# A change to a kernel

A Trainium2 kernel in Tile for eight cores. Each change is traced through the code before it is run; then its result is given, and at the end why.

## The inputs

From the reference program:

~~~python
kernel_name = 'mk_adj_resnorm_d2_adj_r2_2b12ed'
_drawn_inputs = setup_float32
def setup_float32(seed: int=0):
    np.random.seed(seed)
    _w = jnp.asarray
    def _rec_inputs():
        import jax
        import jax.numpy as jnp
        _gk = jax.random.key(0)
        x = -0.000929 + 1 * jax.random.normal(jax.random.fold_in(_gk, 1), (2048, 128), jnp.float32)
        _w = (1.0 + jnp.arange(2048, dtype=jnp.float32)) ** (-0.5)
        _w = _w / _w.mean()
        _pij = jnp.clip(0.000976562 * _w[:, None] * _w[None, :], 0.0, 1.0)
        _a = jax.random.uniform(jax.random.fold_in(_gk, 2), (2048, 2048)) < _pij
        _a = jnp.logical_or(_a, jnp.eye(2048, dtype=bool))
        _af = _a.astype(jnp.float32)
        _af = _af * jax.random.uniform(jax.random.fold_in(_gk, 3), (2048, 2048), jnp.float32, 0.05, 1)
        adj = _af
        return (x, adj)
    x, adj = _rec_inputs()
    def _L0_gnn_setup():
        import jax, jax.numpy as jnp
        import numpy as np
        N = 4096
        D = 128
        key = jax.random.key(0)
        kx, ka, kw1, kw2 = jax.random.split(key, 4)
        x = jax.random.normal(kx, (N, D), dtype=jnp.float32)
        A = jax.random.uniform(ka, (N, N), dtype=jnp.float32)
        s = 0.05
        W1 = jax.random.normal(kw1, (D, D), dtype=jnp.float32) * s
        b1 = jnp.zeros((D,), dtype=jnp.float32)
        W2 = jax.random.normal(kw2, (D, D), dtype=jnp.float32) * s
        b2 = jnp.zeros((D,), dtype=jnp.float32)
        return {'x': x, 'A': A, 'W1': W1, 'b1': b1, 'W2': W2, 'b2': b2}
    _L0_gnn_all = _L0_gnn_setup()
    _L0_gnn_in = {k: v for k, v in _L0_gnn_all.items() if k in ('W1', 'b1', 'W2', 'b2')}
    del _L0_gnn_all
    def _L1_gnn_setup():
        import jax, jax.numpy as jnp
        import numpy as np
        N = 4096
        F_IN = 128
        FILTERS = 128
        EDGE_PROB = 0.004
        key = jax.random.key(0)
        k_x, k_a, k_w1, k_w2, k_w3 = jax.random.split(key, 5)
        x = jax.random.normal(k_x, (N, F_IN), dtype=jnp.float32)
        A = (jax.random.uniform(k_a, (N, N)) < EDGE_PROB).astype(jnp.float32)
        scale = 1.0 / np.sqrt(F_IN)
        W1 = jax.random.normal(k_w1, (F_IN, FILTERS), dtype=jnp.float32) * scale
        W2 = jax.random.normal(k_w2, (F_IN, FILTERS), dtype=jnp.float32) * scale
        W3 = jax.random.normal(k_w3, (F_IN, FILTERS), dtype=jnp.float32) * scale
        return {'x': x, 'A': A, 'W1': W1, 'W2': W2, 'W3': W3}
    _L1_gnn_all = _L1_gnn_setup()
    _L1_gnn_in = {k: v for k, v in _L1_gnn_all.items() if k in ('W1', 'W2', 'W3')}
    del _L1_gnn_all
    return {'x': x, 'adj': adj, 'L0_gnn_W1': _L0_gnn_in['W1'], 'L0_gnn_b1': _L0_gnn_in['b1'], 'L0_gnn_W2': _L0_gnn_in['W2'], 'L0_gnn_b2': _L0_gnn_in['b2'], 'L1_gnn_W1': _L1_gnn_in['W1'], 'L1_gnn_W2': _L1_gnn_in['W2'], 'L1_gnn_W3': _L1_gnn_in['W3']}
def setup_float32(seed=0):
    import zlib
    import numpy as np
    out = dict(_drawn_inputs(seed))
    spreads = {'L0_gnn_b1': (0.0, 0.1), 'L0_gnn_b2': (0.0, 0.1)}
    factors = {}
    for name, (base, spread) in spreads.items():
        noise = np.random.default_rng([zlib.crc32(name.encode()), seed]).standard_normal(out[name].shape)
        drawn = base * np.exp(spread * noise) if base else spread * noise
        out[name] = jnp.asarray(drawn.astype(out[name].dtype))
    for name, factor in factors.items():
        out[name] = (out[name] * factor).astype(out[name].dtype)
    return out
def setup_inputs():
    return {k: jnp.asarray(v).astype(jnp.bfloat16) for k, v in setup_float32(0).items()}
~~~

## The kernel

This version passes the check below.

~~~python
import concourse.bass as bass
from concourse import mybir
from concourse.masks import make_identity
BF = mybir.dt.bfloat16
F32 = mybir.dt.float32
ACT = mybir.ActivationFunctionType
ALU = mybir.AluOpType
ENG = mybir.EngineType
GROUPS = [list(range(8))]
P = 128
F = 128
H = 64
def input_shard_spec():
    return {"adj": (("core_a", "core_b", "hbm"), None)}
def kernel(tc, ins, outs):
    nc = tc.nc
    x, adj, out = ins["x"], ins["adj"], outs[0]
    a_src = adj[:, :].rearrange("(p t) j -> t p j", t=2)
    x_src = x[:, :].rearrange("(r p t) f -> p r (t f)", r=8, t=2)
    o_dst = out[:, :].rearrange("(p v h m t) f -> m h p v (t f)", v=2, h=2, m=2, t=2)
    with (
        tc.sbuf_pool(name="const", bufs=1) as cp,
        tc.sbuf_pool(name="work", bufs=1) as wp,
        tc.psum_pool(name="ptr", bufs=2) as ptr,
        tc.psum_pool(name="pmm", bufs=1) as pmm,
    ):
        every = {}
        mine = {}
        for t in range(2):
            every["h", t] = wp.tile([P, 8, F], BF, name=f"ev_h{t}")
            for n in ("h", "o"):
                mine[n, t] = wp.tile([P, F], BF, name=f"mi_{n}{t}")
            for h in range(2):
                every["o", t, h] = wp.tile([P, 2, 2, F], BF, name=f"ev_o{t}{h}")
            for n in ("u", "t", "v"):
                for h in range(2):
                    every[n, t, h] = wp.tile([P, 8, H], BF, name=f"ev_{n}{t}{h}")
                    mine[n, t, h] = wp.tile([P, H], BF, name=f"mi_{n}{t}{h}")
        with tc.manual_schedule(engines={ENG.PE, ENG.DVE, ENG.Activation, ENG.SP, ENG.Pool}):
            sem, comm = {}, {}
            blocks = []
            def leave():
                blocks.pop().__exit__(None, None, None)
            def enter(stream, *keys):
                if blocks:
                    leave()
                shared = [every[k][:] for k in keys]
                blocks.append(tc.collective(replica_groups=GROUPS, shared_outs=shared, sems=len(keys), stream=stream))
                comm["cur"] = cc = blocks[-1].__enter__()
                for k, one in zip(keys, cc.sems):
                    sem[k], comm[k] = one, cc
            def wait_entry():
                comm["cur"].wait_entry_barrier(synchronizes=[])
            def quarters(n):
                return [(n, t, h) for h in range(2) for t in range(2)]
            enter(0, ("h", 0), ("h", 1), *quarters("u"))
            junk = cp.tile([P, 512], BF, name="junk")
            nc.vector.memset(junk[:], 0.0)
            eps_y = cp.tile([P, 1], F32, name="eps_y")
            nc.vector.memset(eps_y[:], 1e-5)
            eps_9 = cp.tile([P, 1], F32, name="eps_9")
            nc.vector.memset(eps_9[:], 9e-5)
            jact = cp.tile([P, 1], F32, name="jact")
            bank_no = [0]
            def bank(i, name, cols=F):
                bank_no[0] += 1
                return pmm.tile([P, cols], F32, name=f"{name}_{bank_no[0]}", tag=f"bank{i}")
            def warm(n, cols=128, i=5):
                jps = bank(i, "jps", cols)
                for _ in range(n):
                    nc.tensor.matmul(jps[:], junk[:, :P], junk[:, :cols], start=True, stop=True)
            xs = cp.tile([P, 16, F], BF, name="xs")
            anat = {t: cp.tile([P, 2048], BF, name=f"anat{t}") for t in range(2)}
            w = {n: cp.tile([F, F], BF, name=f"w{n}") for n in (1, 2)}
            e0 = cp.tile([P, P], BF, name="e0")
            nc.vector.memset(e0[:], 0.0)
            nc.vector.memset(e0[0:1, :], 1.0)
            brow = {n: cp.tile([P, F], BF, name=f"brow{n}") for n in (1, 2)}
            for n in (1, 2):
                nc.vector.memset(brow[n][:], 0.0)
            wl = cp.tile([P, 3, F], BF, name="wl")
            xown = cp.tile([P, 2, F], BF, name="xown")
            nc.scalar.activation(jact[:], eps_y[:], ACT.Abs_reciprocal_sqrt)
            def load_a(t, lo, hi):
                nc.sync.dma_start(out=anat[t][:, lo * 512:hi * 512], in_=a_src[t, :, lo * 512:hi * 512])
            def load_x(lo, hi):
                nc.sync.dma_start(out=xs[:, 2 * lo:2 * hi, :].rearrange("p (r t) f -> p r (t f)", t=2), in_=x_src[:, lo:hi, :])
            load_a(0, 0, 1)
            load_x(0, 4)
            load_a(0, 1, 2)
            load_a(0, 2, 4)
            load_x(4, 8)
            load_a(1, 0, 2)
            load_a(1, 2, 3)
            nc.sync.dma_start(out=w[1][:], in_=ins["L0_gnn_W1"][:, :])
            load_a(1, 3, 4)
            nc.sync.dma_start(out=w[2][:], in_=ins["L0_gnn_W2"][:, :])
            for i in range(2):
                nc.sync.dma_start(out=wl[:, i, :], in_=ins[f"L1_gnn_W{3 - i}"][:, :])
            ident = cp.tile([P, P], BF, name="ident")
            make_identity(nc, ident[:])
            for n in (1, 2):
                nc.gpsimd.dma_start(out=brow[n][0:1, :], in_=ins[f"L0_gnn_b{n}"][:].unsqueeze(0))
            own = bass.ds(nc.gpsimd.partition_id(), 1)
            nc.gpsimd.tensor_copy(xown[:], xs[:].rearrange("p (r t) f -> p r t f", t=2)[:, own, :, :].squeeze(1))
            nc.gpsimd.dma_start(out=wl[:, 2, :], in_=ins["L1_gnn_W1"][:, :])
            wc = cp.tile([P, 4, F], BF, name="wc")
            cmat = wc[:, 0, :]
            nc.vector.tensor_scalar_add(cmat, ident[:], -1.0 / F)
            spread = cp.tile([P, 2, 2, P], BF, name="spread")
            nc.vector.memset(spread[:], 0.0)
            for m in range(2):
                for t in range(2):
                    src = ident[:].rearrange("p (u m) -> p m u", m=2)[:, m]
                    nc.vector.tensor_scalar_mul(spread[:, m, t, t * H:(t + 1) * H], src, 3.0)
            warm(4, 512)
            at = cp.tile([P, 16, 2, P], BF, name="at")
            turn = [0]
            def transposes(t, lo, hi, eng, own_bank=None):
                i = turn[0] % 4
                turn[0] += 1
                pool, tag = (ptr, "pt") if i % 2 == 0 else (pmm, f"bank{4 + i // 2}")
                if own_bank is not None:
                    pool, tag = pmm, f"bank{own_bank}"
                pt = pool.tile([P, hi - lo, P], BF, name=f"pt{turn[0]}", tag=tag)
                for b in range(lo, hi):
                    blk = anat[t][:].rearrange("p (r j c) -> p r c j", r=8, c=2)[:, b // 2, b % 2, :]
                    nc.tensor.transpose(pt[:, b - lo, :], blk, ident[:])
                dst = at[:, lo:hi, t, :]
                (nc.vector.tensor_copy if eng == "v" else nc.scalar.copy)(dst, pt[:])
            acc = {}
            def part(t, lo, hi):
                for b in range(lo, hi):
                    nc.tensor.matmul(acc[t][:], xs[:, b, :], at[:, b, t, :], start=b == 0, stop=b == 15)
            def part2(t, c):
                for r in range(8):
                    nc.tensor.matmul(acc[t][:], every["h", c][:, r, :], at[:, 2 * r + c, t, :], start=False, stop=c == 1 and r == 7)
            def to_sb(eng, src, name):
                d = wp.tile([P, F], BF, name=name)
                (nc.vector.tensor_copy if eng == "v" else nc.scalar.copy)(d[:], src)
                return d
            def send(*key):
                cc = comm[key]
                inc = cc.remote_dma_broadcast_einops(every[key][:], mine[key][:], remote_sem=sem[key], repeat="R p f -> S p R f")
                cc.wait_inc(sem[key], inc, acquire=[every[key][:]])
            def send_out(m, h):
                key = ("o", m, h)
                cc, inc = comm[key], 0
                for t in range(2):
                    inc += cc.remote_dma_broadcast_einops(
                        every[key][:, :, t, :], mine["o", m][t * H + h:(t + 1) * H:2, :], remote_sem=sem[key],
                        repeat="R (i v) f -> S (R i) v f", sizes={"v": 2},
                    )
                cc.wait_inc(sem[key], inc, acquire=[every[key][:]])
            def bias(dst, n):
                nc.tensor.matmul(dst, brow[n][:], e0[:, :dst.shape[-1]], start=True, stop=False)
            def relu(eng, src, name):
                d = wp.tile([P, P], BF, name=name)
                if eng == "v":
                    nc.vector.tensor_scalar_max(d[:], src, 0.0)
                else:
                    nc.scalar.activation(d[:], src, ACT.Relu)
                return d
            for t in range(2):
                acc[t] = bank(t, "acc")
            def three(lhs, i, out):
                ps = bank(i, "wps", 3 * F)
                for j in range(3):
                    nc.tensor.matmul(ps[:, j * F:(j + 1) * F], lhs[:, j, :], cmat, start=True, stop=True)
                nc.scalar.copy(out, ps[:].rearrange("p (j f) -> p j f", j=3))
            cwT = cp.tile([P, 3, F], BF, name="cwT")
            xT = cp.tile([P, 2, P], BF, name="xT")
            transposes(0, 0, 4, "v")
            warm(3, i=0)
            hp0 = bank(2, "hp")
            bias(hp0[:], 1)
            part(0, 0, 4)
            transposes(0, 4, 8, "v")
            transposes(0, 8, 12, "a")
            transposes(0, 12, 16, "v")
            part(0, 4, 8)
            part(0, 8, 16)
            ax0 = to_sb("v", acc[0][:], "ax0")
            transposes(1, 0, 4, "a")
            transposes(1, 4, 8, "v")
            transposes(1, 8, 10, "v")
            transposes(1, 10, 12, "a")
            part(1, 0, 4)
            nc.tensor.matmul(hp0[:], w[1][:], ax0[:], start=False, stop=True)
            hT0 = relu("a", hp0[:], "hT0")
            part(1, 4, 6)
            transposes(1, 12, 14, "v")
            transposes(1, 14, 15, "a")
            transposes(1, 15, 16, "v", 3)
            part(1, 6, 12)
            gp0 = bank(2, "gp")
            nc.tensor.matmul(gp0[:], hT0[:], w[2][:], start=True, stop=True)
            nc.scalar.copy(mine["h", 0][:], gp0[:])
            send("h", 0)
            part(1, 12, 16)
            ax1 = to_sb("v", acc[1][:], "ax1")
            three(wl, 4, cwT[:])
            hp1 = [bank(0, "hp", H), bank(3, "hp", H)]
            for h in range(2):
                bias(hp1[h][:], 1)
            hT1 = wp.tile([P, P], BF, name="hT1")
            for h in range(2):
                nc.tensor.matmul(hp1[h][:], w[1][:], ax1[:, h * H:(h + 1) * H], start=False, stop=True)
            nc.vector.tensor_scalar_max(hT1[:, :H], hp1[0][:], 0.0)
            nc.scalar.activation(hT1[:, H:], hp1[1][:], ACT.Relu)
            gp1 = [bank(1, "gp", H), bank(2, "gp", H)]
            for h in range(2):
                nc.tensor.matmul(gp1[h][:], hT1[:], w[2][:, h * H:(h + 1) * H], start=True, stop=True)
            nc.vector.tensor_copy(mine["h", 1][:, :H], gp1[0][:])
            nc.scalar.copy(mine["h", 1][:, H:], gp1[1][:])
            send("h", 1)
            three(cwT, 5, wc[:, 1:4, :])
            pt = ptr.tile([P, 2, P], BF, name="ptx", tag="pt")
            for t in range(2):
                nc.tensor.transpose(pt[:, t, :], xown[:, t, :], ident[:])
            nc.vector.tensor_copy(xT[:], pt[:])
            for t in range(2):
                acc[t] = bank(t, "acc")
            cen = {t: ptr.tile([P, F], F32, name=f"cen{t}", tag="pt") for t in range(2)}
            up = {t: bank(4 + t, "up") for t in range(2)}
            sp = {t: bank(2 + t, "sp", 2 * F) for t in range(2)}
            def project(dst, lhs, lo, hi, first):
                nc.tensor.matmul(dst[:], lhs, wc[:, lo:hi, :], start=first, stop=not first)
            for t in range(2):
                bias(acc[t][:], 2)
            for t in range(2):
                part2(t, 0)
            project(cen[0], xT[:, 0, :], 0, 1, True)
            part2(0, 1)
            rT0 = relu("v", acc[0][:], "rT0")
            part2(1, 1)
            rT1 = relu("v", acc[1][:], "rT1")
            project(cen[0], rT0[:], 0, 1, False)
            project(cen[1], xT[:, 1, :], 0, 1, True)
            project(up[0], xT[:, 0, :], 1, 2, True)
            project(up[0], rT0[:], 1, 2, False)
            project(up[1], xT[:, 1, :], 1, 2, True)
            project(cen[1], rT1[:], 0, 1, False)
            project(up[1], rT1[:], 1, 2, False)
            for t, rT in ((0, rT0), (1, rT1)):
                project(sp[t], xT[:, t, :], 2, 4, True)
                project(sp[t], rT[:], 2, 4, False)
            warm(14, i=1)
            y = {t: wp.tile([P, F], BF, name=f"y{t}") for t in range(2)}
            side = {t: wp.tile([P, 2, F], F32, name=f"side{t}") for t in range(2)}
            sq = wp.tile([P, F], F32, name="sq")
            ss = {}
            def col(name):
                return wp.tile([P, 1], F32, name=name)
            def squares(name, src):
                a = col(f"ss{name}")
                nc.scalar.activation(sq[:, :src.shape[-1]], src, ACT.Square, accum_out=a[:])
                return a
            def rsqrt(name, a, eps):
                rs = col(f"rs{name}")
                nc.scalar.activation(rs[:], a[:], ACT.Abs_reciprocal_sqrt, scale=1.0 / F, bias=eps[:])
                return rs
            enter(1, *quarters("t"))
            wait_entry()
            rs = {}
            for t in range(2):
                rs[t] = rsqrt(f"y{t}", squares(f"y{t}", cen[t][:]), eps_y)
            for h in range(2):
                for t in range(2):
                    nc.vector.tensor_scalar_mul(mine["u", t, h][:], up[t][:, h * H:(h + 1) * H], rs[t][:])
                    send("u", t, h)
            enter(2, *quarters("v"))
            for t in range(2):
                nc.scalar.mul(y[t][:], cen[t][:], rs[t][:])
            for t in range(2):
                nc.vector.tensor_scalar_mul(side[t][:], sp[t][:].rearrange("p (j f) -> p j f", j=2), rs[t][:])
            zp = {(t, 0): bank(4 + t, "zp", H) for t in range(2)}
            for t in range(2):
                zp[t, 1] = ptr.tile([P, H], F32, name=f"zp{t}", tag="pt")
            def row_tile(b, t):
                return at[:, b, t, :]
            def out_tile(b, m):
                return at[:, b, :, :].rearrange("p t (u m) -> p m (t u)", m=2)[:, m]
            def rows(out_ap, src, t, c, h, start, stop, lhs=row_tile):
                for r in range(8):
                    nc.tensor.matmul(out_ap, lhs(2 * r + c, t), every[src, c, h][:, r, :], start=start and r == 0, stop=stop and r == 7)
            def step(src, dst, j, order, after):
                ps = {}
                for h, t, c in order:
                    first = (h, t) not in ps
                    if first:
                        ps[h, t] = bank(2 * h + t, "st", H)
                    rows(ps[h, t][:], src, t, c, h, first, not first)
                    if not first:
                        nc.vector.tensor_tensor(mine[dst, t, h][:], ps[h, t][:], side[t][:, j, h * H:(h + 1) * H], op=ALU.add)
                        send(dst, t, h)
                        after.get((t, h), lambda: None)()
            step("u", "t", 0, ((0, 0, 0), (0, 1, 0), (0, 0, 1), (0, 1, 1), (1, 0, 0), (1, 0, 1), (1, 1, 0), (1, 1, 1)),
                 {(0, 1): wait_entry})
            def residual(h):
                for t in range(2):
                    for m in range(2):
                        nc.tensor.matmul(zp[m, h][:], spread[:, m, t, :], y[t][:, h * H:(h + 1) * H], start=t == 0, stop=False)
            residual(0)
            step("t", "v", 1, ((0, 0, 0), (0, 1, 0), (0, 1, 1), (0, 0, 1), (1, 1, 0), (1, 1, 1), (1, 0, 1), (1, 0, 0)),
                 {(0, 0): lambda: enter(3, *[("o", t, k) for t in (1, 0) for k in range(2)]), (1, 1): wait_entry})
            residual(1)
            eps_z, seen = {}, set()
            for h, t, c in ((0, 1, 1), (0, 0, 1), (0, 0, 0), (0, 1, 0), (1, 1, 1), (1, 1, 0), (1, 0, 1), (1, 0, 0)):
                last = (h, t) in seen
                seen.add((h, t))
                rows(zp[t, h][:], "v", t, c, h, False, last, out_tile)
                if last and h == 0:
                    a = squares(f"zh{t}", zp[t, 0][:])
                    eps_z[t] = col(f"epsz{t}")
                    nc.scalar.activation(eps_z[t][:], a[:], ACT.Identity, scale=1.0 / F, bias=eps_9[:])
                if last and h == 1:
                    rz = rsqrt(f"z{t}", squares(f"z{t}", zp[t, 1][:]), eps_z[t])
                    nc.vector.tensor_scalar_mul(mine["o", t][:, :H], zp[t, 0][:], rz[:])
                    nc.scalar.mul(mine["o", t][:, H:], zp[t, 1][:], rz[:])
                    for k in range(2):
                        send_out(t, k)
            leave()
            for t in (1, 0):
                for k in range(2):
                    nc.sync.dma_start(out=o_dst[t, k], in_=every["o", t, k][:].rearrange("p v t f -> p v (t f)"))
~~~

## The check

Each version is built for the chip and then run in the instruction-level simulator with its race detector on. The run must end, and the outputs must be finite and agree with the reference within bounds. A version can fail by a data race, a semaphore race, a deadlock, NaN or inf, wrong values, a read of memory that it has not written, or a refusal by the build. The simulator fills memory that was never written with NaN and refuses most reads of bytes that still belong to an earlier tile. Tile gives a tile its slot at its first write; tiles of one tag take their slots in the order in which the code first writes them, while other ready work may be reordered; a deadlock over slots is found when the kernel is built.

## Change 1, to the kernel above

~~~diff
--- before.py
+++ after.py
@@ -1,5 +1,6 @@
 import concourse.bass as bass
 from concourse import mybir
+from concourse.bass import MultiPartitionAP
 from concourse.masks import make_identity
 BF = mybir.dt.bfloat16
 F32 = mybir.dt.float32
@@ -17,7 +18,7 @@
     x, adj, out = ins["x"], ins["adj"], outs[0]
     a_src = adj[:, :].rearrange("(p t) j -> t p j", t=2)
     x_src = x[:, :].rearrange("(r p t) f -> p r (t f)", r=8, t=2)
-    o_dst = out[:, :].rearrange("(p v h m t) f -> m h p v (t f)", v=2, h=2, m=2, t=2)
+    o_dst = out[:, :].rearrange("(p h v m t) f -> m h p v (t f)", v=2, h=2, m=2, t=2)
     with (
         tc.sbuf_pool(name="const", bufs=1) as cp,
         tc.sbuf_pool(name="work", bufs=1) as wp,
@@ -92,8 +93,8 @@
             load_x(4, 8)
             load_a(1, 0, 2)
             load_a(1, 2, 3)
+            load_a(1, 3, 4)
             nc.sync.dma_start(out=w[1][:], in_=ins["L0_gnn_W1"][:, :])
-            load_a(1, 3, 4)
             nc.sync.dma_start(out=w[2][:], in_=ins["L0_gnn_W2"][:, :])
             for i in range(2):
                 nc.sync.dma_start(out=wl[:, i, :], in_=ins[f"L1_gnn_W{3 - i}"][:, :])
@@ -145,11 +146,12 @@
                 cc.wait_inc(sem[key], inc, acquire=[every[key][:]])
             def send_out(m, h):
                 key = ("o", m, h)
+                src = mine["o", m][:].rearrange("(t i h v) f -> t h i v f", t=2, h=2, v=2)
                 cc, inc = comm[key], 0
                 for t in range(2):
                     inc += cc.remote_dma_broadcast_einops(
-                        every[key][:, :, t, :], mine["o", m][t * H + h:(t + 1) * H:2, :], remote_sem=sem[key],
-                        repeat="R (i v) f -> S (R i) v f", sizes={"v": 2},
+                        every[key][:, :, t, :], MultiPartitionAP.from_ap(src[t, h]), remote_sem=sem[key],
+                        repeat="R i v f -> S (R i) v f",
                     )
                 cc.wait_inc(sem[key], inc, acquire=[every[key][:]])
             def bias(dst, n):
@@ -171,27 +173,26 @@
             cwT = cp.tile([P, 3, F], BF, name="cwT")
             xT = cp.tile([P, 2, P], BF, name="xT")
             transposes(0, 0, 4, "v")
-            warm(3, i=0)
+            warm(6, i=0)
+            transposes(0, 4, 8, "v")
+            part(0, 0, 4)
+            transposes(0, 8, 12, "a")
+            transposes(0, 12, 16, "v")
+            part(0, 4, 16)
+            ax0 = to_sb("v", acc[0][:], "ax0")
             hp0 = bank(2, "hp")
             bias(hp0[:], 1)
-            part(0, 0, 4)
-            transposes(0, 4, 8, "v")
-            transposes(0, 8, 12, "a")
-            transposes(0, 12, 16, "v")
-            part(0, 4, 8)
-            part(0, 8, 16)
-            ax0 = to_sb("v", acc[0][:], "ax0")
             transposes(1, 0, 4, "a")
             transposes(1, 4, 8, "v")
             transposes(1, 8, 10, "v")
             transposes(1, 10, 12, "a")
             part(1, 0, 4)
-            nc.tensor.matmul(hp0[:], w[1][:], ax0[:], start=False, stop=True)
-            hT0 = relu("a", hp0[:], "hT0")
-            part(1, 4, 6)
             transposes(1, 12, 14, "v")
             transposes(1, 14, 15, "a")
             transposes(1, 15, 16, "v", 3)
+            part(1, 4, 6)
+            nc.tensor.matmul(hp0[:], w[1][:], ax0[:], start=False, stop=True)
+            hT0 = relu("a", hp0[:], "hT0")
             part(1, 6, 12)
             gp0 = bank(2, "gp")
             nc.tensor.matmul(gp0[:], hT0[:], w[2][:], start=True, stop=True)
~~~

### Trace

1. The hunks, in order.
- Import: adds the name `MultiPartitionAP`.
- Loads: `load_a(1, 3, 4)` now comes before the `w[1]` load, both on the SP queue.
- `send_out`: a view `src` of `mine["o", m]` split as `(t i h v)`; the operand becomes `MultiPartitionAP.from_ap(src[t, h])`, the repeat string becomes `"R i v f -> S (R i) v f"`, and `sizes` is gone. Semaphores and destinations `every["o", m, h]` keep their names.
- Front half: `warm(6, i=0)` for `warm(3, i=0)`; `transposes(0, 4, 8, "v")` goes ahead of `part(0, 0, 4)`; `part(0, 4, 8)` and `part(0, 8, 16)` merge; `hp0` (bank2) and its bias move after `ax0`; the last three transposes of t=1 go ahead of the `w[1]` matmul and `hT0`; `part(1, 4, 6)` moves with them.

2. Which row does partition q of `mine["o", m]` hold? `a_src` splits local rows as `(p t)`, so column c of `at[:, b, t, c]` is local row 2c+t. `out_tile` uses `"p t (u m) -> p m (t u)"`, hence c=2u+m and q=64t+u. The local row is 4u+2m+t.

3. Does the new send agree with the new store? `"(t i h v) f"` with t=h=v=2 leaves i=16, so q=64t+4i+2h+v and u=4i+2h+v. The local row is 16i+8h+4v+2m+t. The receiver puts it at partition 16R+i, index v, slot t of `every["o", m, h]`. `o_dst` reads row 16p+8h+4v+2m+t with p=16R+i, which is 256R+16i+8h+4v+2m+t.
- First: R=0, i=0, h=v=m=t=0 gives row 0 on both sides.
- Middle: R=3, i=5, h=1, v=0, m=1, t=1 gives q=64+20+2=86, u=22, local 88+2+1=91, global 859. The store gives 16·53+8+2+1=859.
- Last: R=7, i=15, all ones gives q=127, u=63, local 255, global 2047. The store gives 16·127+15=2047.

The old form had u=4i+2v+h with 8v+4h. Both sides exchanged h and v together, so the layout closes.

4. Are the shapes consistent? `src[t, h]` is (i=16, v=2, f=128). R contributes 8, so `(R i)` is 128. The destination slice `every[key][:, :, t, :]` is [128, 2, 128]. Neither i nor v needs a size now, because both are dims of the operand. The final DMA is unchanged in shape: `o_dst[t, k]` is [128, 2, 256], with (t f) contiguous since t has the smallest row step and m the next.

5. Is the source legal? Its i dim steps four partitions and its v dim steps one. The Trainium skill's DMA page warns that an SBUF-side pattern whose non-leading dim steps whole partitions mis-addresses, because the partition comes from dim 0 only. A bare `src[t, h]` given to a plain DMA would fall under that warning. Here the operand is explicitly wrapped by `MultiPartitionAP.from_ap`, a type whose name declares several partition dims, and it goes to the einops broadcast rather than to a plain `dma_start`. The old call gave one partition dim and asked the broadcast itself to split it by `(i v)`, with v at a two-partition step going to a free dim of the destination. So such a split was already part of the transfer. How `from_ap` is lowered is not printed. The question stays as a residual risk, without a printed line that shows a fault.

6. Does the send read finished data? Before `send_out(t, k)` come `tensor_scalar_mul(mine["o", t][:, :H], ...)` and `nc.scalar.mul(mine["o", t][:, H:], ...)`. Together they write all 128 partitions and columns 0..127, and the view is of that same tile. Over k=0,1 and t=0,1 the four 32-partition sets 64t+{4i+2h+v} cover all 128 partitions once. Every `every[key]` is filled by two sends with distinct slot t, so their writes are disjoint.

7. Are the semaphore values intact? `inc` still sums two broadcasts, and `cc.wait_inc(sem[key], inc, ...)` awaits the sum on the key's own semaphore. No key is shared between sends. `comm[key]` is set by `enter(3, ...)`, which is not touched.

8. Does the bank0 tag stay sound? `acc[0]` is named early but first written by `part(0, 0, 4)`. The `jps` tile of `warm(6, i=0)` is written before that, by six matmuls of 128 columns, and has no reader. Its release needs only those PE instructions, which come first. `acc[0]`'s b=0 matmul has `start=True`, so the junk is overwritten.

9. Transpose slots: the calls on `turn` keep their order, so the banks are the same. Turns 0–3 take ptr, bank4, ptr, bank5; turns 4–7 repeat these; turn 8 takes ptr, turn 9 bank4, turn 10 its own bank3. Bank4 at turn 5 waits for the DVE copy of turn 1, and turn 9 for the DVE copy of turn 5. ptr at turn 4 waits for turn 0's copy; ptr at turn 8 waits for turn 4's ACT copy, which ACT issues before its copy of turn 7. All these releases stand earlier in the code than the write that needs them.

10. Could an engine order close a cycle? DVE runs the copies of turns 0, 1, 3, then `ax0`, then turns 5, 6, 8, 10. `ax0` waits for `part(0, 4, 16)`, which needs turn 2 (ACT) and turns 1 and 3 (DVE), all earlier. PE then runs the bias and turns 4–7. `part(1, 0, 4)` needs turn 4's ACT copy, which follows turn 2's on ACT. After turns 8–10, `part(1, 4, 6)` needs turn 5. The `w[1]` matmul needs `ax0`, done earlier on DVE. ACT now does turn 9's copy before `hT0`; that copy needs only a PE transpose issued before the `w[1]` matmul. Every edge points back in the code, so no cycle forms.

11. Accumulation: the old `part(0, 4, 8)` plus `part(0, 8, 16)` is b=4..15, and `part(0, 4, 16)` is the same; b=15 has `stop`. The t=1 chain is still 0..3, 4..5, 6..11, 12..15, with `at` blocks 12..15 written before `part(1, 12, 16)`. Hidden bits: `hp0`'s bias starts bank2 and its group closes with the `w[1]` matmul. The intervening transposes use ptr, bank4, bank5 and bank3, and `part(1, ...)` uses bank1, so no clear hits bank2. `gp0` takes bank2 after `hT0` has read `hp0`. Bank3 goes from turn 10 to `hp1[1]`, after the DVE copy.

12. Loads: `load_a(1, 3, 4)` writes `anat1` columns 1536..2047 and the `w[1]` load writes another tile. Neither overlaps the other, so only timing changes. The bias row is read later than before. No tile has been added.

13. Weighing. The index algebra, bank reuse, engine orders and counts all close. The riskiest new access is the two-partition-dim source in `send_out`; `MultiPartitionAP.from_ap(src[t, h])` with `"R i v f -> S (R i) v f"` matches the destination in shape and rows. What remains is a refusal or mis-addressing inside that wrapper, which no printed line shows. The forecast is a pass.

Verdict before the run: it passes the check (chance of passing: 82 in 100).

### Result

The version was refused by the build.

~~~text
AssertionError: an SBUF operand that walks partition rows in a dim other than its first is built with AP.rearrange_multi_partition, not passed as a plain AP: AP(tensor=Tile(name='mi_o1_125', shape=VecI64([128, 128]), dtype=dt.bfloat16, base_partition=0, manual_sbuf_range=None, manual_base_name=None, donated_from=None), offset=0, ap=[[512, 16], [128, 2], [1, 128]], const_val=None, runtime_checks=(), dep_tracking_offset=None)
~~~

## Trying a fix

The build refuses the operand of `send_out`. In the message, `ap=[[512, 16], [128, 2], [1, 128]]` on a [128, 128] tile is i at 512 / 128 = 4 partitions, v at one partition, f along the row. Offset 0 in `mi_o1` is `src[0, 0]` of `mine["o", 1]`, whose sends come first. The change's `rearrange` and `MultiPartitionAP.from_ap(src[t, h])` set it off: the view is still a plain AP whose second dim walks partitions. A repair must deliver row 64t+4i+2h+v to partition 16R+i, index v. For fixed v these rows have one step of four, so a plain slice per v needs no second partition dim and no unprinted call form. Indexing the result of `rearrange_multi_partition` would rest on unprinted behaviour. No other printed operand has this form.

~~~diff
--- before.py
+++ after.py
@@ -147,11 +147,11 @@
             def send_out(m, h):
                 key = ("o", m, h)
-                src = mine["o", m][:].rearrange("(t i h v) f -> t h i v f", t=2, h=2, v=2)
                 cc, inc = comm[key], 0
                 for t in range(2):
-                    inc += cc.remote_dma_broadcast_einops(
-                        every[key][:, :, t, :], MultiPartitionAP.from_ap(src[t, h]), remote_sem=sem[key],
-                        repeat="R i v f -> S (R i) v f",
-                    )
+                    for v in range(2):
+                        inc += cc.remote_dma_broadcast_einops(
+                            every[key][:, v, t, :], mine["o", m][t * H + 2 * h + v:(t + 1) * H:4, :], remote_sem=sem[key],
+                            repeat="R i f -> S (R i) f",
+                        )
                 cc.wait_inc(sem[key], inc, acquire=[every[key][:]])
             def bias(dst, n):
~~~

Each slice starts at 64t+2h+v and steps by four, giving 16 rows; eight senders fill the 128 partitions of one (v, t) slot. The four slots of a key are disjoint, and `o_dst` keeps the matching row order. There are now four broadcasts per key, and `inc` sums all four before the wait. The new risks are the doubled number of sends, 16 in the last block, and the shorter repeat string. Both forms stay close to printed ones, so a pass is likely. Chance of passing: 84 in 100.

The patched version passed the check.

The run confirms that single-step slices satisfy the build and that the four broadcasts per key are right in order and values; the patched version was not run on a chip. This cures the fault: no operand walks rows in a second dim. It gives up the `MultiPartitionAP` operand, whose import is left unused, and doubles the sends. The load and front-half hunks ran together with it, so none is proven alone.

## Why change 1 failed

The rule comes from the message: an SBUF operand that walks partition rows in a dim other than its first must be built with `AP.rearrange_multi_partition`, not passed as a plain AP. Before the change, `mine["o", m][t * H + h:(t + 1) * H:2, :]` had one partition dim, and only `repeat` split it. Whether the assertion fires inside `from_ap` or later is not shown.

On a chip. The build refuses this version, so no program exists and nothing reaches a chip.

The trace in hindsight. Step 5 went wrong. It found the right place, the i step of four partitions and the v step of one, and cited the DMA warning, then let the wrapper's name, "a type whose name declares several partition dims", reduce the question to a residual risk. Nothing printed shows `from_ap` accepting a plain rearranged AP. Step 5 also took the split that `repeat` makes in the transfer as support for a split already present in the operand. The pattern with two row-walking dims was visible before the run and deserved more than "residual risk".

Step 13 repeats the error: a match in shape says nothing about legality. Step 7 is loose in one word, which plays no part in the refusal: `cc.wait_inc` does not itself await the sum. It declares the count, and this core's later accesses of `every[key]` wait for it. The algebra of step 3 holds, and the patched version keeps that `o_dst`.

To carry over. When a change replaces a single-partition-dim SBUF slice by a rearranged view, write out its [step, count] list; if a dim after the first steps a whole row, do not take a wrapper's name as proof that the builder accepts it.
